# A change to a kernel

A Trainium2 kernel in Tile. Each change is traced through the code before it is run; then its result is given, and at the end why.

## The inputs

The reference program's inputs, by name, type and shape:

~~~text
x: float32 [32, 64, 256]
ctx_2048: float32 [32, 64, 256]
L0_attn_Wq: float32 [256, 256]
L0_attn_bq: float32 [256]
L0_attn_Wk: float32 [256, 256]
L0_attn_bk: float32 [256]
L0_attn_Wv: float32 [256, 256]
L0_attn_bv: float32 [256]
L0_xattn_W_q: float32 [64, 64]
L0_xattn_W_k: float32 [64, 64]
L0_xattn_W_v: float32 [64, 64]
L0_xattn_W_o: float32 [64, 64]
L0_ffn_gate_kernel: float32 [256, 8]
L0_ffn_w0_kernel: float32 [8, 256, 512]
L0_ffn_w1_kernel: float32 [8, 256, 512]
L0_ffn_wo_kernel: float32 [8, 512, 256]
~~~

## The kernel

This version passes the check below.

~~~python
from contextlib import ExitStack
import concourse.bass as bass
import concourse.tile as tile
from concourse import mybir
from concourse.masks import make_identity
from concourse._compat import with_exitstack
F32 = mybir.dt.float32
AF = mybir.ActivationFunctionType
ALU = mybir.AluOpType
AX = mybir.AxisListType
PSUM = bass.MemoryType.PSUM
P = 128
C = 256
S = 64
HD = 16
NE = 8
MLP = 512
EPS = 1e-5
NEG = -1.0e9
MASK0, HM16, HM32, LOWER, NCONST = 0, 128, 136, 140, 204
@with_exitstack
def kernel_body(
    ctx: ExitStack,
    tc: tile.TileContext,
    x: bass.AP,
    cx: bass.AP,
    wqkv: bass.AP,
    bqk: bass.AP,
    bv: bass.AP,
    wx: bass.AP,
    gate: bass.AP,
    w0: bass.AP,
    w1: bass.AP,
    wo: bass.AP,
    consts: bass.AP,
    out: bass.AP,
):
    nc = tc.nc
    NT = x.shape[0]
    NTILE = NT // P
    LEAD = 4
    DONE = object()
    TPC = 2
    NCHUNK = NTILE // TPC
    CT = TPC * P
    NB = 4
    BT = NT // NB
    TPB = BT // P
    NX = C // 8
    keep = ctx.enter_context(tc.tile_pool(name="keep", bufs=1))
    wexp = ctx.enter_context(tc.tile_pool(name="wexp", bufs=2))
    ident = keep.tile([P, P], F32, tag="ident", name="ident")
    make_identity(nc, ident)
    mhalf = keep.tile([P, TPC], F32, tag="mhalf", name="mhalf")
    nc.gpsimd.memset(mhalf, -0.5)
    cst = keep.tile([P, NCONST], F32, tag="cst", name="cst")
    w_sb = keep.tile([P, 2, 3, C], F32, tag="w_sb", name="w_sb")
    bqk_sb = keep.tile([P, 2, 2], F32, tag="bqk_sb", name="bqk_sb")
    bq4 = keep.tile([P, 2], F32, tag="bq4", name="bq4")
    bv_sb = keep.tile([P, C], F32, tag="bv_sb", name="bv_sb")
    wx_sb = keep.tile([P, 4, P], F32, tag="wx_sb", name="wx_sb")
    gate_sb = keep.tile([P, 2, NE], F32, tag="gate_sb", name="gate_sb")
    xr = [
        keep.tile([P, C], F32, tag=f"xr{t}", name=f"xr{t}") for t in range(NTILE)
    ]
    xnT3 = [
        keep.tile([P, 2, BT], F32, tag=f"xnT3_{b}", name=f"xnT3_{b}") for b in range(NB)
    ]
    comb = [
        keep.tile([P, TPC, NE], F32, tag=f"comb{c}", name=f"comb{c}")
        for c in range(NCHUNK)
    ]
    x_v = x.rearrange("(c t p) d -> c p t d", p=P, t=TPC)
    cx_v = cx.rearrange("(c t p) d -> c p t d", p=P, t=TPC)
    out_v = out.rearrange("(t p) d -> t p d", p=P)
    def load_expert(e):
        w0e = wexp.tile([P, 2, MLP], F32, tag="w0e", name=f"w0e{e}")
        w1e = wexp.tile([P, 2, MLP], F32, tag="w1e", name=f"w1e{e}")
        woe = wexp.tile([P, MLP // P, C], F32, tag="woe", name=f"woe{e}")
        nc.sync.dma_start(w0e, w0[e].rearrange("(k p) m -> p k m", p=P))
        nc.sync.dma_start(w1e, w1[e].rearrange("(k p) m -> p k m", p=P))
        nc.sync.dma_start(woe, wo[e].rearrange("(k p) d -> p k d", p=P))
        return w0e, w1e, woe
    experts = {}
    with tc.tile_pool(name="io", bufs=6) as io, tc.tile_pool(
        name="pa", bufs=2
    ) as pa, tc.tile_pool(name="blk", bufs=1) as blk, tc.tile_pool(
        name="sm", bufs=4
    ) as sm, tc.tile_pool(name="ps_b", bufs=2, space=PSUM) as ps_b, tc.tile_pool(
        name="ps_s", bufs=4, space=PSUM
    ) as ps_s:
        NV = 5
        v1 = [
            blk.tile([P, 2, 8, 2, HD + 1], F32, tag=f"v1_{i}", name=f"v1_{i}")
            for i in range(NV)
        ]
        v2 = [
            blk.tile([P, 2, 4, 2, NX + 1], F32, tag=f"v2_{i}", name=f"v2_{i}")
            for i in range(NV)
        ]
        for v, n in [(v, HD) for v in v1] + [(v, NX) for v in v2]:
            nc.gpsimd.memset(v, 0.0)
            for a in range(2):
                rows = slice(S * a, S * a + S)
                for b in range(2):
                    nc.gpsimd.memset(v[rows, b, :, a, n : n + 1], 1.0)
        def load_chunk(c):
            x_sb = io.tile([P, TPC, C], F32, tag="x_sb", name=f"x_sb{c}")
            nc.sync.dma_start(x_sb, x_v[c])
            cx_sb = io.tile([P, TPC, C], F32, tag="cx_sb", name=f"cx_sb{c}")
            nc.sync.dma_start(cx_sb, cx_v[c])
            return x_sb, cx_sb
        nc.gpsimd.memset(wx_sb, 0.0)
        loaded, projected, logits = {0: load_chunk(0)}, {}, {}
        nc.sync.dma_start(w_sb, wqkv.rearrange("(k p) w o -> p k w o", p=P))
        nc.sync.dma_start(bqk_sb, bqk)
        nc.sync.dma_start(bv_sb, bv.to_broadcast([P, C]))
        nc.sync.dma_start(cst, consts)
        for b in range(2):
            rows = slice(S * b, S * b + S)
            nc.sync.dma_start(wx_sb[rows, :, rows], wx)
        nc.sync.dma_start(gate_sb, gate.rearrange("(k p) e -> p k e", p=P))
        nc.vector.tensor_scalar_mul(bq4, bqk_sb[:, 0, :], 0.25)
        mask = cst[:, MASK0:HM16].rearrange("p (o k) -> p o k", o=2)
        hm16 = cst[:, HM16:HM32]
        hm32 = cst[:, HM32:LOWER]
        lower = cst[:, LOWER:NCONST].rearrange("p (e f) -> p e f", e=NE)
        def layernorm(ins, outs, tag):
            n = len(ins)
            mv = sm.tile([P, n, 2], F32, tag=f"mv{n}", name=f"mv_{tag}")
            for i, t in enumerate(ins):
                st = sm.tile([P, 6], F32, tag="st", name=f"st_{tag}_{i}")
                nc.vector.bn_stats(st, t)
                nc.vector.bn_aggr(mv[:, i, :], st)
            ve = sm.tile([P, n], F32, tag=f"ve{n}", name=f"ve_{tag}")
            nc.vector.tensor_scalar_add(ve, mv[:, :, 1], EPS)
            rs = sm.tile([P, n], F32, tag=f"rs{n}", name=f"rs_{tag}")
            nc.gpsimd.tensor_tensor(rs, ve, mhalf[:, :n], ALU.pow)
            for i, (t, o) in enumerate(zip(ins, outs)):
                nc.vector.tensor_scalar(
                    o, t, mv[:, i, 0:1], rs[:, i : i + 1], ALU.subtract, ALU.mult
                )
        def transposed(src, dst, tag):
            pt = ps_s.tile([P, 512], F32, tag="s", name=f"ptr_{tag}")
            for k in range(2):
                nc.tensor.transpose(
                    pt[:, k * P : k * P + P], src[:, k * P : k * P + P], ident
                )
            nc.scalar.copy(dst, pt[:, : 2 * P].rearrange("p (k t) -> p k t", k=2))
        def project(c):
            if c not in loaded:
                loaded[c] = load_chunk(c)
            x_sb, _ = loaded[c]
            xn = pa.tile([P, TPC, C], F32, tag="xn", name=f"xn{c}")
            layernorm(
                [x_sb[:, t, :] for t in range(TPC)],
                [xn[:, t, :] for t in range(TPC)],
                f"a{c}",
            )
            yield
            xnT = pa.tile([P, 2, CT], F32, tag="xnT", name=f"xnT{c}", bufs=3)
            for t in range(TPC):
                transposed(xn[:, t, :], xnT[:, :, t * P : t * P + P], f"a{c}_{t}")
            yield
            qT = pa.tile([P, 2, CT], F32, tag="qT", name=f"qT{c}", bufs=3)
            kT = pa.tile([P, 2, CT], F32, tag="kT", name=f"kT{c}", bufs=3)
            projected[c] = xnT, qT, kT
            for w in range(2):
                pq = ps_s.tile([P, 2, CT], F32, tag="s", name=f"pq_{c}_{w}")
                for o in range(2):
                    for k in range(2):
                        nc.tensor.matmul(
                            pq[:, o, :],
                            w_sb[:, k, w, o * P : o * P + P],
                            xnT[:, k, :],
                            start=k == 0,
                            stop=k == 1,
                        )
                    if w == 0:
                        nc.scalar.activation(
                            qT[:, o, :],
                            pq[:, o, :],
                            AF.Identity,
                            bias=bq4[:, o : o + 1],
                            scale=0.25,
                        )
                    else:
                        nc.scalar.activation(
                            kT[:, o, :],
                            pq[:, o, :],
                            AF.Identity,
                            bias=bqk_sb[:, 1, o : o + 1],
                        )
        def self_attention(n):
            c, t = divmod(n, TPC)
            xnT, qT, kT = projected[c]
            cols = slice(t * P, t * P + P)
            v = v1[n % NV]
            pv = ps_s.tile([P, 2, P], F32, tag="s", name=f"pv{n}")
            for b in range(2):
                for a in range(2):
                    for k in range(2):
                        nc.tensor.matmul(
                            pv[S * a : S * a + S, b, :],
                            xnT[:, k, t * P + S * b : t * P + S * b + S],
                            w_sb[:, k, 2, a * P : a * P + P],
                            start=k == 0,
                            stop=k == 1,
                        )
            for a in range(2):
                rows = slice(S * a, S * a + S)
                nc.vector.tensor_tensor(
                    v[rows, :, :, a, 0:HD],
                    pv[rows].rearrange("p b (h d) -> p b h d", d=HD),
                    bv_sb[rows, a * P : a * P + P]
                    .rearrange("p (h d) -> p h d", d=HD)
                    .unsqueeze(1)
                    .to_broadcast([S, 2, 8, HD]),
                    ALU.add,
                )
            kb = pa.tile([P, 2, 2, 8, S], F32, tag="kb", name=f"kb{n}")
            for o in range(2):
                nc.gpsimd.tensor_tensor(
                    kb[:, o],
                    kT[:, o, cols]
                    .rearrange("p (b k) -> p b k", b=2)
                    .unsqueeze(2)
                    .to_broadcast([P, 2, 8, S]),
                    hm16.unsqueeze(1).unsqueeze(3).to_broadcast([P, 2, 8, S]),
                    ALU.mult,
                )
            yield
            psc = ps_b.tile([P, 2, 8, S], F32, tag="b", name=f"psc{n}")
            for o in range(2):
                for b in range(2):
                    nc.tensor.matmul(
                        psc[S * b : S * b + S, o, :, :],
                        qT[:, o, t * P + S * b : t * P + S * b + S],
                        kb[:, o, b],
                        start=True,
                        stop=True,
                    )
            pr = pa.tile([P, 16, S], F32, tag="pr", name=f"pr{n}")
            nc.vector.tensor_tensor(
                pr.rearrange("p (o h) k -> p o h k", o=2),
                psc,
                mask.unsqueeze(2).to_broadcast([P, 2, 8, S]),
                ALU.add,
            )
            mx = sm.tile([P, 16], F32, tag="mx", name=f"mx{n}")
            nc.vector.tensor_reduce(mx, pr, AX.X, ALU.max)
            nc.gpsimd.tensor_tensor(
                pr, pr, mx.unsqueeze(2).to_broadcast([P, 16, S]), ALU.subtract
            )
            nc.scalar.activation(pr, pr, AF.Exp)
            yield
            prf = pr.rearrange("p h k -> p (h k)")
            ppt = ps_b.tile([P, 8, P], F32, tag="b", name=f"ppt{n}")
            for h in range(8):
                nc.tensor.transpose(ppt[:, h, :], prf[:, h * P : h * P + P], ident)
            pt = pa.tile([P, 8, P], F32, tag="pt", name=f"pt{n}")
            nc.scalar.copy(pt, ppt)
            yield
            po = ps_s.tile([P, 8, 2, HD + 1], F32, tag="s", name=f"po{n}")
            for h in range(8):
                for b in range(2):
                    nc.tensor.matmul(
                        po[S * b : S * b + S, h],
                        pt[:, h, S * b : S * b + S],
                        v[:, b, h],
                        start=True,
                        stop=True,
                    )
            pof = po.rearrange("p h a d -> p (h a) d")
            rd = sm.tile([P, 16], F32, tag="rd", name=f"rd{n}")
            nc.vector.reciprocal(rd, pof[:, :, HD])
            at = pa.tile([P, 16, HD], F32, tag="at", name=f"at{n}")
            nc.vector.tensor_tensor(
                at,
                pof[:, :, 0:HD],
                rd.unsqueeze(2).to_broadcast([P, 16, HD]),
                ALU.mult,
            )
            nc.gpsimd.tensor_tensor(
                xr[n], loaded[c][0][:, t, :], at.rearrange("p h d -> p (h d)"), ALU.add
            )
        def cross_attention(n):
            c, t = divmod(n, TPC)
            ctxt = loaded[c][1][:, t, :]
            v = v2[n % NV]
            xn2 = pa.tile([P, C], F32, tag="xn2", name=f"xn2_{n}", bufs=6)
            layernorm([xr[n]], [xn2], f"b{n}")
            yield
            pqk = ps_s.tile([P, 2, 2, P], F32, tag="s", name=f"pqk{n}")
            for w, src in ((1, ctxt), (0, xn2)):
                for k in range(2):
                    nc.tensor.matmul(
                        pqk[:, w, k, :],
                        src[:, k * P : k * P + P],
                        wx_sb[:, w, :],
                        start=True,
                        stop=True,
                    )
            qT2 = pa.tile([P, 2, P], F32, tag="qT2", name=f"qT2_{n}")
            nc.scalar.copy(qT2, pqk[:, 0])
            kb2 = pa.tile([P, 2, 2, 4, S], F32, tag="kb2", name=f"kb2_{n}")
            nc.vector.tensor_tensor(
                kb2.rearrange("p k b h e -> p (k b) h e"),
                pqk[:, 1]
                .rearrange("p k (b e) -> p (k b) e", b=2)
                .unsqueeze(2)
                .to_broadcast([P, 4, 4, S]),
                hm32.unsqueeze(1).unsqueeze(3).to_broadcast([P, 4, 4, S]),
                ALU.mult,
            )
            pv2 = ps_s.tile([P, 2, 4, NX], F32, tag="s", name=f"pv2_{n}")
            ctx_h = ctxt.rearrange("p (h a d) -> p a h d", a=2, d=NX)
            for b in range(2):
                for a in range(2):
                    nc.tensor.matmul(
                        pv2[S * a : S * a + S, b],
                        wx_sb[:, 2, S * b : S * b + S],
                        ctx_h[:, a],
                        start=True,
                        stop=True,
                    )
            for a in range(2):
                rows = slice(S * a, S * a + S)
                nc.scalar.copy(v[rows, :, :, a, 0:NX], pv2[rows])
            yield
            psc = ps_s.tile([P, 2, 4, S], F32, tag="s", name=f"psc2_{n}")
            for k in range(2):
                for b in range(2):
                    nc.tensor.matmul(
                        psc[S * b : S * b + S, k],
                        qT2[:, k, S * b : S * b + S],
                        kb2[:, k, b],
                        start=True,
                        stop=True,
                    )
            pscf = psc.rearrange("p k h e -> p (k h) e")
            mx = sm.tile([P, 8], F32, tag="mx2", name=f"mx2_{n}")
            nc.vector.tensor_reduce(mx, pscf, AX.X, ALU.max)
            pr = pa.tile([P, 8, S], F32, tag="pr2", name=f"pr2_{n}")
            nc.vector.tensor_tensor(
                pr, pscf, mx.unsqueeze(2).to_broadcast([P, 8, S]), ALU.subtract
            )
            nc.scalar.activation(pr, pr, AF.Exp, scale=float(NX) ** -0.5)
            yield
            prf = pr.rearrange("p h e -> p (h e)")
            ppt = ps_s.tile([P, 4, P], F32, tag="s", name=f"ppt2_{n}")
            for h in range(4):
                nc.tensor.transpose(ppt[:, h, :], prf[:, h * P : h * P + P], ident)
            pt = pa.tile([P, 4, P], F32, tag="pt2", name=f"pt2_{n}")
            nc.scalar.copy(pt, ppt)
            yield
            po = ps_s.tile([P, 4, 2, NX + 1], F32, tag="s", name=f"po2_{n}")
            for h in range(4):
                for b in range(2):
                    nc.tensor.matmul(
                        po[S * b : S * b + S, h],
                        pt[:, h, S * b : S * b + S],
                        v[:, b, h],
                        start=True,
                        stop=True,
                    )
            pof = po.rearrange("p h a d -> p (h a) d")
            rd = sm.tile([P, 8], F32, tag="rd2", name=f"rd2_{n}")
            nc.vector.reciprocal(rd, pof[:, :, NX])
            at = pa.tile([P, 8, NX], F32, tag="at2", name=f"at2_{n}")
            nc.vector.tensor_tensor(
                at, pof[:, :, 0:NX], rd.unsqueeze(2).to_broadcast([P, 8, NX]), ALU.mult
            )
            nc.gpsimd.tensor_tensor(
                xn2, xn2, at.rearrange("p h d -> p (h d)"), ALU.subtract
            )
            yield
            pw = ps_s.tile([P, C], F32, tag="s", name=f"pw{n}")
            nc.tensor.matmul(pw, wx_sb[:, 3, :], xn2, start=True, stop=True)
            nc.vector.tensor_tensor(xr[n], xr[n], pw, ALU.add)
        def gate_logits(n):
            c, t = divmod(n, TPC)
            xn3 = pa.tile([P, C], F32, tag="xn3", name=f"xn3_{n}")
            layernorm([xr[n]], [xn3], f"c{n}")
            yield
            b, at = n // TPB, n % TPB * P
            transposed(xn3, xnT3[b][:, :, at : at + P], f"c{n}")
            if t == 0:
                logits[c] = sm.tile([P, TPC, NE], F32, tag="lg", name=f"lg{c}")
            pg = ps_s.tile([P, NE], F32, tag="s", name=f"pg{n}")
            for k in range(2):
                nc.tensor.matmul(
                    pg,
                    xnT3[b][:, k, at : at + P],
                    gate_sb[:, k, :],
                    start=k == 0,
                    stop=k == 1,
                )
            nc.vector.tensor_copy(logits[c][:, t, :], pg)
        def route(c):
            lg = logits[c]
            full = [P, TPC, NE, NE]
            own = lg.unsqueeze(3).to_broadcast(full)
            other = lg.unsqueeze(2).to_broadcast(full)
            ahead = sm.tile(full, F32, tag="ahead", name=f"ahead{c}")
            tied = sm.tile(full, F32, tag="tied", name=f"tied{c}")
            nc.vector.tensor_tensor(tied, other, own, ALU.is_equal)
            nc.vector.tensor_tensor(
                tied, tied, lower.unsqueeze(1).to_broadcast(full), ALU.mult
            )
            nc.vector.tensor_tensor(ahead, other, own, ALU.is_gt)
            nc.vector.tensor_tensor(ahead, ahead, tied, ALU.add)
            rank = sm.tile([P, TPC, NE], F32, tag="rank", name=f"rank{c}")
            nc.vector.tensor_reduce(rank, ahead, AX.X, ALU.add)
            top = sm.tile([P, TPC], F32, tag="top", name=f"top{c}")
            nc.vector.tensor_reduce(top, lg, AX.X, ALU.max)
            wide = [P, TPC, NE]
            nc.vector.tensor_tensor(
                lg, lg, top.unsqueeze(2).to_broadcast(wide), ALU.subtract
            )
            nc.scalar.activation(lg, lg, AF.Exp)
            sel = sm.tile(wide, F32, tag="sel", name=f"sel{c}")
            nc.vector.scalar_tensor_tensor(sel, rank, 2.0, lg, ALU.is_lt, ALU.mult)
            den = sm.tile([P, TPC], F32, tag="den", name=f"den{c}")
            nc.vector.tensor_reduce(den, sel, AX.X, ALU.add)
            nc.vector.reciprocal(den, den)
            nc.vector.tensor_tensor(
                comb[c], sel, den.unsqueeze(2).to_broadcast(wide), ALU.mult
            )
        def tile_steps(n):
            yield from self_attention(n)
            yield
            yield from cross_attention(n)
            yield
            yield from gate_logits(n)
            if n % TPC == TPC - 1:
                yield
                route(n // TPC)
        active = []
        tick = 0
        while tick < NTILE + LEAD or active:
            c, late = divmod(tick, TPC)
            if late == 0 and c < NCHUNK:
                active.append(project(c))
                if 1 <= c <= 2:
                    experts[c - 1] = load_expert(c - 1)
            if 0 <= tick - LEAD < NTILE:
                active.append(tile_steps(tick - LEAD))
            active = [g for g in active if next(g, DONE) is not DONE]
            tick += 1
    with tc.tile_pool(name="inter", bufs=2) as ip, tc.tile_pool(
        name="sig", bufs=3
    ) as sp, tc.tile_pool(name="ps_h", bufs=2, space=PSUM) as ps_h, tc.tile_pool(
        name="ps_o", bufs=3, space=PSUM
    ) as ps_o:
        NM = MLP // P
        for e in range(NE):
            w0e, w1e, woe = experts[e] if e in experts else load_expert(e)
            for b in range(NB):
                it = ip.tile([P, NM, BT], F32, tag="it", name=f"it{e}_{b}")
                for m in range(NM):
                    h0 = ps_h.tile([P, BT], F32, tag="h0", name=f"h0_{e}_{b}_{m}")
                    h1 = ps_h.tile([P, BT], F32, tag="h1", name=f"h1_{e}_{b}_{m}")
                    for h, w in ((h0, w0e), (h1, w1e)):
                        for k in range(2):
                            nc.tensor.matmul(
                                h,
                                w[:, k, m * P : m * P + P],
                                xnT3[b][:, k, :],
                                start=k == 0,
                                stop=k == 1,
                            )
                    sg = sp.tile([P, BT], F32, tag="sg", name=f"sg{e}_{b}_{m}")
                    nc.scalar.activation(sg, h0, AF.Sigmoid)
                    nc.vector.tensor_tensor(sg, h0, sg, ALU.mult)
                    nc.vector.tensor_tensor(it[:, m, :], h1, sg, ALU.mult)
                for t in range(TPB):
                    n = b * TPB + t
                    po = ps_o.tile([P, C], F32, tag="o", name=f"eo{e}_{n}")
                    for m in range(NM):
                        nc.tensor.matmul(
                            po,
                            it[:, m, t * P : t * P + P],
                            woe[:, m, :],
                            start=m == 0,
                            stop=m == NM - 1,
                        )
                    nc.vector.scalar_tensor_tensor(
                        xr[n],
                        po,
                        comb[n // TPC][:, n % TPC, e : e + 1],
                        xr[n],
                        ALU.mult,
                        ALU.add,
                    )
                    if e == NE - 1:
                        nc.sync.dma_start(out_v[n], xr[n])
def _constants(np):
    pos = np.arange(S)
    kinds = []
    for shift in (0, 16):
        at = (pos - shift) % S
        seen = (at[:, None] // 32 == at[None, :] // 32) & (at[None, :] <= at[:, None])
        kinds.append(np.where(seen, 0.0, NEG))
    mask = np.tile(np.concatenate(kinds, 1), (2, 1))
    rows = np.arange(P)[:, None]
    hm16 = rows // 16 == np.arange(8)[None, :]
    hm32 = rows // 32 == np.arange(4)[None, :]
    lower = np.arange(NE)[None, :] < np.arange(NE)[:, None]
    lower = np.tile(lower.reshape(1, -1), (P, 1))
    return np.ascontiguousarray(
        np.concatenate([mask, hm16, hm32, lower], 1).astype(np.float32)
    )
_OUT = (32, 64, 256)
def kernel(**inputs):
    import numpy as np
    import concourse.bacc as bacc
    from concourse.bass_utils import run_bass_kernel_spmd
    i = {k: np.asarray(v) for k, v in inputs.items()}
    def by_parity(a):
        s = a.shape[:-1]
        a = a.reshape(*s, 8, 2, HD)
        return np.swapaxes(a, -3, -2).reshape(*s, C)
    wq, wk, wv = (i[f"L0_attn_W{n}"].T for n in "qkv")
    arrays = {
        "x": i["x"].reshape(-1, C),
        "cx": i["ctx_2048"].reshape(-1, C),
        "wqkv": np.stack([wq, wk, by_parity(wv)], 1),
        "bqk": np.stack(
            [i["L0_attn_bq"].reshape(2, P).T, i["L0_attn_bk"].reshape(2, P).T], 1
        ),
        "bv": by_parity(i["L0_attn_bv"].reshape(1, C)),
        "wx": np.stack([i[f"L0_xattn_W_{n}"].T for n in "qkvo"], 1),
        "gate": i["L0_ffn_gate_kernel"],
        "w0": i["L0_ffn_w0_kernel"],
        "w1": i["L0_ffn_w1_kernel"],
        "wo": i["L0_ffn_wo_kernel"],
        "consts": _constants(np),
    }
    nc = bacc.Bacc("TRN2", target_bir_lowering=False, num_devices=1)
    feed, args = {}, []
    for name, a in arrays.items():
        a = np.ascontiguousarray(a)
        feed[f"in_{name}"] = a
        args.append(
            nc.dram_tensor(
                f"in_{name}", a.shape, mybir.dt.from_np(a.dtype), kind="ExternalInput"
            ).ap()
        )
    rows = _OUT[0] * _OUT[1]
    args.append(nc.dram_tensor("out_0", (rows, C), F32, kind="ExternalOutput").ap())
    with tile.TileContext(nc) as tc:
        kernel_body(tc, *args)
    r = run_bass_kernel_spmd(nc, [feed], core_ids=[0])
    return r.results[0]["out_0"].reshape(_OUT)
~~~

## The check

Each version is built for the chip and then run in the instruction-level simulator with its race detector on. The run must end, and the outputs must be finite and agree with the reference within bounds. A version can fail by a data race, a semaphore race, a deadlock, NaN or inf, wrong values, a read of memory that it has not written, or a refusal by the build. The simulator fills memory that was never written with NaN and refuses most reads of bytes that still belong to an earlier tile. Tile gives a tile its slot at its first write; tiles of one tag take their slots in the order in which the code first writes them, while other ready work may be reordered; a deadlock over slots is found when the kernel is built.

## Change 1, to the kernel above

~~~diff
--- before.py
+++ after.py
@@ -5,6 +5,10 @@
 from concourse.masks import make_identity
 from concourse._compat import with_exitstack
 F32 = mybir.dt.float32
+F32R = mybir.dt.float32r
+BF16 = mybir.dt.bfloat16
+I32 = mybir.dt.int32
+U32 = mybir.dt.uint32
 AF = mybir.ActivationFunctionType
 ALU = mybir.AluOpType
 AX = mybir.AxisListType
@@ -17,7 +21,12 @@
 MLP = 512
 EPS = 1e-5
 NEG = -1.0e9
-MASK0, HM16, HM32, LOWER, NCONST = 0, 128, 136, 140, 204
+CAP = 640
+ROW = 265
+WCOL, ICOL = 256, 264
+MASK0, HM16, HM32, IOTA, EBASE, TOKEN, TRASH, POS, NCONST = (
+    0, 128, 136, 140, 148, 156, 172, 188, 188 + (2048 - CAP) // 128
+)
 @with_exitstack
 def kernel_body(
     ctx: ExitStack,
@@ -43,12 +52,15 @@
     TPC = 2
     NCHUNK = NTILE // TPC
     CT = TPC * P
-    NB = 4
-    BT = NT // NB
-    TPB = BT // P
+    NB = CAP // P
+    NOV = (NT - CAP) // P
+    NM = MLP // P
     NX = C // 8
     keep = ctx.enter_context(tc.tile_pool(name="keep", bufs=1))
-    wexp = ctx.enter_context(tc.tile_pool(name="wexp", bufs=2))
+    wraw = ctx.enter_context(tc.tile_pool(name="wraw", bufs=1))
+    wexp = {}
+    wexp[0] = ctx.enter_context(tc.tile_pool(name="wexp", bufs=1))
+    xs = nc.dram_tensor("routed_rows", (NE * NT, ROW), F32, kind="Internal").ap()
     ident = keep.tile([P, P], F32, tag="ident", name="ident")
     make_identity(nc, ident)
     mhalf = keep.tile([P, TPC], F32, tag="mhalf", name="mhalf")
@@ -60,27 +72,48 @@
     bv_sb = keep.tile([P, C], F32, tag="bv_sb", name="bv_sb")
     wx_sb = keep.tile([P, 4, P], F32, tag="wx_sb", name="wx_sb")
     gate_sb = keep.tile([P, 2, NE], F32, tag="gate_sb", name="gate_sb")
-    xr = [
-        keep.tile([P, C], F32, tag=f"xr{t}", name=f"xr{t}") for t in range(NTILE)
-    ]
-    xnT3 = [
-        keep.tile([P, 2, BT], F32, tag=f"xnT3_{b}", name=f"xnT3_{b}") for b in range(NB)
-    ]
-    comb = [
-        keep.tile([P, TPC, NE], F32, tag=f"comb{c}", name=f"comb{c}")
-        for c in range(NCHUNK)
-    ]
+    xr = {}
+    cum = [keep.tile([P, NE], BF16, tag=f"cum{i}", name=f"cum{i}") for i in range(2)]
+    tri = keep.tile([P, P], BF16, tag="tri", name="tri")
+    ones = keep.tile([P, P], BF16, tag="ones", name="ones")
+    count = keep.tile([P, NE], F32, tag="count", name="count")
+    beyond = keep.tile([P, 1], I32, tag="beyond", name="beyond")
+    pad = wraw.tile([P, NB, ROW], F32, tag="w0", name="pad")
     x_v = x.rearrange("(c t p) d -> c p t d", p=P, t=TPC)
     cx_v = cx.rearrange("(c t p) d -> c p t d", p=P, t=TPC)
     out_v = out.rearrange("(t p) d -> t p d", p=P)
+    def scatter(dst, index, src, group, **kw):
+        i = nc.gpsimd.indirect_dma_start(
+            out=dst,
+            out_offset=bass.IndirectOffsetOnAxis(ap=index, axis=0),
+            in_=src,
+            in_offset=None,
+            **kw,
+        ).ins
+        tc.declare_no_dep(i, group=group, reason="distinct rows")
+        tc.add_to_no_dep_group(group, i)
+    def split(hi, lo, src, low=None):
+        nc.scalar.copy(hi, src)
+        (low or nc.vector).tensor_tensor(lo, src, hi.bitcast(F32), ALU.subtract)
+    def load_raw(e):
+        raw = [
+            wraw.tile([P, 2, MLP], F32, tag="w0", name=f"w0_{e}"),
+            wraw.tile([P, 2, MLP], F32, tag="w1", name=f"w1_{e}"),
+            wraw.tile([P, NM, C], F32, tag="wo", name=f"wo_{e}"),
+        ]
+        for t, w in zip(raw, (w0, w1, wo)):
+            nc.sync.dma_start(t, w[e].rearrange("(k p) m -> p k m", p=P))
+        return raw
     def load_expert(e):
-        w0e = wexp.tile([P, 2, MLP], F32, tag="w0e", name=f"w0e{e}")
-        w1e = wexp.tile([P, 2, MLP], F32, tag="w1e", name=f"w1e{e}")
-        woe = wexp.tile([P, MLP // P, C], F32, tag="woe", name=f"woe{e}")
-        nc.sync.dma_start(w0e, w0[e].rearrange("(k p) m -> p k m", p=P))
-        nc.sync.dma_start(w1e, w1[e].rearrange("(k p) m -> p k m", p=P))
-        nc.sync.dma_start(woe, wo[e].rearrange("(k p) d -> p k d", p=P))
-        return w0e, w1e, woe
+        parts = []
+        for n, raw in zip(("w0", "w1", "wo"), load_raw(e)):
+            hl = [
+                wexp[e % 2].tile(list(raw.shape), F32R, tag=f"{n}{i}", name=f"{n}{i}_{e}")
+                for i in "hl"
+            ]
+            split(*hl, raw)
+            parts.append(hl)
+        return parts
     experts = {}
     with tc.tile_pool(name="io", bufs=6) as io, tc.tile_pool(
         name="pa", bufs=2
@@ -101,9 +134,9 @@
         for v, n in [(v, HD) for v in v1] + [(v, NX) for v in v2]:
             nc.gpsimd.memset(v, 0.0)
             for a in range(2):
-                rows = slice(S * a, S * a + S)
+                part = slice(S * a, S * a + S)
                 for b in range(2):
-                    nc.gpsimd.memset(v[rows, b, :, a, n : n + 1], 1.0)
+                    nc.gpsimd.memset(v[part, b, :, a, n : n + 1], 1.0)
         def load_chunk(c):
             x_sb = io.tile([P, TPC, C], F32, tag="x_sb", name=f"x_sb{c}")
             nc.sync.dma_start(x_sb, x_v[c])
@@ -111,20 +144,35 @@
             nc.sync.dma_start(cx_sb, cx_v[c])
             return x_sb, cx_sb
         nc.gpsimd.memset(wx_sb, 0.0)
-        loaded, projected, logits = {0: load_chunk(0)}, {}, {}
+        loaded, projected, logits, rows = {0: load_chunk(0)}, {}, {}, {}
         nc.sync.dma_start(w_sb, wqkv.rearrange("(k p) w o -> p k w o", p=P))
         nc.sync.dma_start(bqk_sb, bqk)
         nc.sync.dma_start(bv_sb, bv.to_broadcast([P, C]))
         nc.sync.dma_start(cst, consts)
         for b in range(2):
-            rows = slice(S * b, S * b + S)
-            nc.sync.dma_start(wx_sb[rows, :, rows], wx)
+            part = slice(S * b, S * b + S)
+            nc.sync.dma_start(wx_sb[part, :, part], wx)
         nc.sync.dma_start(gate_sb, gate.rearrange("(k p) e -> p k e", p=P))
         nc.vector.tensor_scalar_mul(bq4, bqk_sb[:, 0, :], 0.25)
         mask = cst[:, MASK0:HM16].rearrange("p (o k) -> p o k", o=2)
         hm16 = cst[:, HM16:HM32]
-        hm32 = cst[:, HM32:LOWER]
-        lower = cst[:, LOWER:NCONST].rearrange("p (e f) -> p e f", e=NE)
+        hm32 = cst[:, HM32:IOTA]
+        iota = cst[:, IOTA:EBASE]
+        ebase = cst[:, EBASE:TOKEN]
+        nc.gpsimd.memset(pad, 0.0)
+        nc.gpsimd.memset(cum[0], 0.0)
+        nc.gpsimd.memset(ones, 1.0)
+        nc.gpsimd.memset(tri, 1.0)
+        nc.gpsimd.affine_select(
+            out=tri, in_=tri, pattern=[[1, P]], compare_op=ALU.is_gt,
+            fill=0.0, base=0, channel_multiplier=-1,
+        )
+        nc.sync.dma_start(out_v[NTILE : NTILE + NB].rearrange("b p d -> p b d"), pad[:, :, :C])
+        nc.vector.tensor_copy(pad[:, :, ICOL], cst[:, TRASH : TRASH + NB])
+        for e in range(NE):
+            nc.sync.dma_start(
+                xs[e * NT : e * NT + CAP].rearrange("(b p) d -> p b d", p=P), pad
+            )
         def layernorm(ins, outs, tag):
             n = len(ins)
             mv = sm.tile([P, n, 2], F32, tag=f"mv{n}", name=f"mv_{tag}")
@@ -208,11 +256,11 @@
                             stop=k == 1,
                         )
             for a in range(2):
-                rows = slice(S * a, S * a + S)
+                part = slice(S * a, S * a + S)
                 nc.vector.tensor_tensor(
-                    v[rows, :, :, a, 0:HD],
-                    pv[rows].rearrange("p b (h d) -> p b h d", d=HD),
-                    bv_sb[rows, a * P : a * P + P]
+                    v[part, :, :, a, 0:HD],
+                    pv[part].rearrange("p b (h d) -> p b h d", d=HD),
+                    bv_sb[part, a * P : a * P + P]
                     .rearrange("p (h d) -> p h d", d=HD)
                     .unsqueeze(1)
                     .to_broadcast([S, 2, 8, HD]),
@@ -281,6 +329,7 @@
                 rd.unsqueeze(2).to_broadcast([P, 16, HD]),
                 ALU.mult,
             )
+            xr[n] = pa.tile([P, C], F32, tag="xr", name=f"xr{n}", bufs=11)
             nc.gpsimd.tensor_tensor(
                 xr[n], loaded[c][0][:, t, :], at.rearrange("p h d -> p (h d)"), ALU.add
             )
@@ -325,8 +374,8 @@
                         stop=True,
                     )
             for a in range(2):
-                rows = slice(S * a, S * a + S)
-                nc.scalar.copy(v[rows, :, :, a, 0:NX], pv2[rows])
+                part = slice(S * a, S * a + S)
+                nc.scalar.copy(v[part, :, :, a, 0:NX], pv2[part])
             yield
             psc = ps_s.tile([P, 2, 4, S], F32, tag="s", name=f"psc2_{n}")
             for k in range(2):
@@ -380,53 +429,83 @@
             nc.vector.tensor_tensor(xr[n], xr[n], pw, ALU.add)
         def gate_logits(n):
             c, t = divmod(n, TPC)
-            xn3 = pa.tile([P, C], F32, tag="xn3", name=f"xn3_{n}")
+            nc.sync.dma_start(out_v[n], xr[n])
+            if t == 0:
+                rows[c] = pa.tile([P, TPC, ROW], F32, tag="rows", name=f"rows{c}", bufs=3)
+                logits[c] = sm.tile([P, TPC, NE], F32, tag="lg", name=f"lg{c}")
+            xn3 = rows[c][:, t, :C]
             layernorm([xr[n]], [xn3], f"c{n}")
             yield
-            b, at = n // TPB, n % TPB * P
-            transposed(xn3, xnT3[b][:, :, at : at + P], f"c{n}")
-            if t == 0:
-                logits[c] = sm.tile([P, TPC, NE], F32, tag="lg", name=f"lg{c}")
+            xnT3 = pa.tile([P, 2, P], F32, tag="xnT3", name=f"xnT3_{n}")
+            transposed(xn3, xnT3, f"c{n}")
             pg = ps_s.tile([P, NE], F32, tag="s", name=f"pg{n}")
             for k in range(2):
                 nc.tensor.matmul(
-                    pg,
-                    xnT3[b][:, k, at : at + P],
-                    gate_sb[:, k, :],
-                    start=k == 0,
-                    stop=k == 1,
+                    pg, xnT3[:, k, :], gate_sb[:, k, :], start=k == 0, stop=k == 1
                 )
             nc.vector.tensor_copy(logits[c][:, t, :], pg)
         def route(c):
-            lg = logits[c]
-            full = [P, TPC, NE, NE]
-            own = lg.unsqueeze(3).to_broadcast(full)
-            other = lg.unsqueeze(2).to_broadcast(full)
-            ahead = sm.tile(full, F32, tag="ahead", name=f"ahead{c}")
-            tied = sm.tile(full, F32, tag="tied", name=f"tied{c}")
-            nc.vector.tensor_tensor(tied, other, own, ALU.is_equal)
-            nc.vector.tensor_tensor(
-                tied, tied, lower.unsqueeze(1).to_broadcast(full), ALU.mult
-            )
-            nc.vector.tensor_tensor(ahead, other, own, ALU.is_gt)
-            nc.vector.tensor_tensor(ahead, ahead, tied, ALU.add)
-            rank = sm.tile([P, TPC, NE], F32, tag="rank", name=f"rank{c}")
-            nc.vector.tensor_reduce(rank, ahead, AX.X, ALU.add)
-            top = sm.tile([P, TPC], F32, tag="top", name=f"top{c}")
-            nc.vector.tensor_reduce(top, lg, AX.X, ALU.max)
-            wide = [P, TPC, NE]
-            nc.vector.tensor_tensor(
-                lg, lg, top.unsqueeze(2).to_broadcast(wide), ALU.subtract
-            )
-            nc.scalar.activation(lg, lg, AF.Exp)
-            sel = sm.tile(wide, F32, tag="sel", name=f"sel{c}")
-            nc.vector.scalar_tensor_tensor(sel, rank, 2.0, lg, ALU.is_lt, ALU.mult)
+            lg, row = logits[c], rows[c]
+            top = sm.tile([P, TPC, NE], F32, tag="top", name=f"top{c}")
+            arg = sm.tile([P, TPC, NE], U32, tag="arg", name=f"arg{c}")
+            for t in range(TPC):
+                nc.vector.max(top[:, t, :], lg[:, t, :])
+                nc.vector.max_index(arg[:, t, :], top[:, t, :], lg[:, t, :])
+            argf = sm.tile([P, TPC, 2], F32, tag="argf", name=f"argf{c}")
+            nc.vector.tensor_copy(argf, arg[:, :, 0:2])
+            full = [P, TPC, 2, NE]
+            hot = sm.tile(full, F32, tag="hot", name=f"hot{c}")
+            for t in range(TPC):
+                nc.vector.tensor_tensor(
+                    hot[:, t],
+                    iota.unsqueeze(1).to_broadcast([P, 2, NE]),
+                    argf[:, t].unsqueeze(2).to_broadcast([P, 2, NE]),
+                    ALU.is_equal,
+                )
+            sel = sm.tile([P, TPC, NE], BF16, tag="sel", name=f"sel{c}")
+            nc.vector.tensor_tensor(sel, hot[:, :, 0], hot[:, :, 1], ALU.add)
+            pos = ps_s.tile([P, TPC, NE], F32, tag="s", name=f"pos{c}")
+            for t in range(TPC):
+                nc.tensor.matmul(pos[:, t], ones, cum[0], start=True, stop=False)
+                for u in range(t):
+                    nc.tensor.matmul(pos[:, t], ones, sel[:, u], start=False, stop=False)
+                nc.tensor.matmul(pos[:, t], tri, sel[:, t], start=False, stop=True)
+            place = sm.tile([P, TPC, NE], F32, tag="place", name=f"place{c}")
+            nc.vector.tensor_tensor(
+                place, pos, ebase.unsqueeze(1).to_broadcast([P, TPC, NE]), ALU.add
+            )
+            slot = sm.tile([P, TPC, 2], F32, tag="slot", name=f"slot{c}")
+            for t in range(TPC):
+                nc.gpsimd.tensor_tensor(cum[0], cum[0], sel[:, t], ALU.add)
+                at = sm.tile([P, 2, NE], F32, tag="at", name=f"at{c}_{t}")
+                nc.vector.tensor_tensor(
+                    at, hot[:, t], place[:, t].unsqueeze(1).to_broadcast([P, 2, NE]), ALU.mult
+                )
+                nc.vector.tensor_reduce(slot[:, t], at, AX.X, ALU.add)
+            sloti = sm.tile([P, TPC, 2], I32, tag="sloti", name=f"sloti{c}")
+            nc.vector.tensor_copy(sloti, slot)
+            w = sm.tile([P, TPC, 2], F32, tag="w", name=f"w{c}")
+            nc.vector.tensor_tensor(
+                w, top[:, :, 0:2], top[:, :, 0:1].to_broadcast([P, TPC, 2]), ALU.subtract
+            )
+            nc.scalar.activation(w, w, AF.Exp)
             den = sm.tile([P, TPC], F32, tag="den", name=f"den{c}")
-            nc.vector.tensor_reduce(den, sel, AX.X, ALU.add)
+            nc.vector.tensor_tensor(den, w[:, :, 0], w[:, :, 1], ALU.add)
             nc.vector.reciprocal(den, den)
             nc.vector.tensor_tensor(
-                comb[c], sel, den.unsqueeze(2).to_broadcast(wide), ALU.mult
-            )
+                w, w, den.unsqueeze(2).to_broadcast([P, TPC, 2]), ALU.mult
+            )
+            for t in range(TPC):
+                nc.vector.tensor_tensor(
+                    hot[:, t], hot[:, t], w[:, t].unsqueeze(2).to_broadcast([P, 2, NE]), ALU.mult
+                )
+            nc.vector.tensor_tensor(
+                row[:, :, WCOL : WCOL + NE], hot[:, :, 0], hot[:, :, 1], ALU.add
+            )
+            nc.vector.tensor_copy(row[:, :, ICOL], cst[:, TOKEN + c * TPC : TOKEN + c * TPC + TPC])
+            for t in range(TPC):
+                for k in range(2):
+                    scatter(xs, sloti[:, t, k : k + 1], row[:, t], "rows")
         def tile_steps(n):
             yield from self_attention(n)
             yield
@@ -442,59 +521,165 @@
             c, late = divmod(tick, TPC)
             if late == 0 and c < NCHUNK:
                 active.append(project(c))
-                if 1 <= c <= 2:
-                    experts[c - 1] = load_expert(c - 1)
+                if c == 2:
+                    experts[0] = load_expert(0)
             if 0 <= tick - LEAD < NTILE:
                 active.append(tile_steps(tick - LEAD))
             active = [g for g in active if next(g, DONE) is not DONE]
             tick += 1
-    with tc.tile_pool(name="inter", bufs=2) as ip, tc.tile_pool(
-        name="sig", bufs=3
-    ) as sp, tc.tile_pool(name="ps_h", bufs=2, space=PSUM) as ps_h, tc.tile_pool(
-        name="ps_o", bufs=3, space=PSUM
-    ) as ps_o:
-        NM = MLP // P
+        pc = ps_s.tile([P, NE], F32, tag="s", name="pc")
+        nc.tensor.matmul(pc, ones, cum[0], start=True, stop=True)
+        nc.vector.tensor_copy(count, pc)
+        most = keep.tile([P, 1], F32, tag="most", name="most")
+        nc.vector.tensor_reduce(most, count, AX.X, ALU.max)
+        nc.vector.tensor_scalar(most, most, float(P - 1 - CAP), 0.0, ALU.add, ALU.max)
+        nc.vector.tensor_copy(beyond, most)
+        nc.vector.tensor_single_scalar(beyond, beyond, 7, op=ALU.arith_shift_right)
+    def swiglu(h0, h1, width, dst):
+        sg = sp.tile([P, width], F32, tag="sg", name="sg")
+        nc.scalar.activation(sg, h0, AF.Sigmoid)
+        nc.vector.tensor_tensor(sg, h0, sg, ALU.mult)
+        nc.vector.tensor_tensor(dst, h1, sg, ALU.mult)
+    with tc.tile_pool(name="xg", bufs=2) as xp, tc.tile_pool(
+        name="inter", bufs=2
+    ) as ip, tc.tile_pool(name="sig", bufs=3) as sp, tc.tile_pool(
+        name="ps_t", bufs=2, space=PSUM
+    ) as ps_t, tc.tile_pool(name="ps_h", bufs=2, space=PSUM) as ps_h, tc.tile_pool(
+        name="ps_o", bufs=2, space=PSUM
+    ) as ps_o, tc.tile_pool(name="wexp1", bufs=1) as wexp[1]:
+        NH = 2
+        W = CAP // NH
+        def fetch(e):
+            xg = xp.tile([P, NB, ROW], F32, tag="xg", name=f"xg{e}")
+            nc.sync.dma_start(
+                xg, xs[e * NT : e * NT + CAP].rearrange("(b p) d -> p b d", p=P)
+            )
+            ids = xp.tile([P, NB], I32, tag="ids", name=f"ids{e}")
+            nc.vector.tensor_copy(ids, xg[:, :, ICOL])
+            return xg, ids
+        def turn(e, xg):
+            xh = xp.tile([P, 2, CAP], F32R, tag="xh", name=f"xh{e}")
+            xl = xp.tile([P, 2, CAP], F32R, tag="xl", name=f"xl{e}")
+            for b in range(NB):
+                pt = ps_t.tile([P, 2, P], F32, tag="t", name=f"pt{e}_{b}")
+                for k in range(2):
+                    nc.tensor.transpose(pt[:, k], xg[:, b, k * P : k * P + P], ident)
+                at = slice(b * P, b * P + P)
+                split(xh[:, :, at], xl[:, :, at], pt)
+            return xh, xl
+        weights = {0: experts[0]}
+        got = {0: fetch(0)}
+        turned = {0: turn(0, got[0][0])}
         for e in range(NE):
-            w0e, w1e, woe = experts[e] if e in experts else load_expert(e)
+            if e + 1 < NE:
+                weights[e + 1] = load_expert(e + 1)
+                got[e + 1] = fetch(e + 1)
+            (w0h, w0l), (w1h, w1l), (woh, wol) = weights.pop(e)
+            xh, xl = turned.pop(e)
+            xg, ids = got.pop(e)
+            ith = ip.tile([P, NM, CAP], F32R, tag="ith", name=f"ith{e}")
+            itl = ip.tile([P, NM, CAP], F32R, tag="itl", name=f"itl{e}")
+            for c in range(NH):
+                at = slice(c * W, c * W + W)
+                for m in range(NM):
+                    of = slice(m * P, m * P + P)
+                    h0 = ps_h.tile([P, W], F32, tag="h0", name=f"h0_{e}_{c}_{m}")
+                    h1 = ps_h.tile([P, W], F32, tag="h1", name=f"h1_{e}_{c}_{m}")
+                    for h, wh, wl in ((h0, w0h, w0l), (h1, w1h, w1l)):
+                        terms = [
+                            (k, a, b) for k in range(2) for a, b in ((wh, xh), (wh, xl), (wl, xh))
+                        ]
+                        for i, (k, a, b) in enumerate(terms):
+                            nc.tensor.matmul(
+                                h, a[:, k, of], b[:, k, at], start=i == 0, stop=i == len(terms) - 1
+                            )
+                    it = sp.tile([P, W], F32, tag="it", name=f"it{e}_{c}_{m}")
+                    swiglu(h0, h1, W, it)
+                    split(ith[:, m, at], itl[:, m, at], it, nc.gpsimd)
+            if e + 1 < NE:
+                turned[e + 1] = turn(e + 1, got[e + 1][0])
             for b in range(NB):
-                it = ip.tile([P, NM, BT], F32, tag="it", name=f"it{e}_{b}")
-                for m in range(NM):
-                    h0 = ps_h.tile([P, BT], F32, tag="h0", name=f"h0_{e}_{b}_{m}")
-                    h1 = ps_h.tile([P, BT], F32, tag="h1", name=f"h1_{e}_{b}_{m}")
-                    for h, w in ((h0, w0e), (h1, w1e)):
+                at = slice(b * P, b * P + P)
+                po = ps_o.tile([P, C], F32, tag="o", name=f"po{e}_{b}")
+                terms = [
+                    (m, a, w) for m in range(NM) for a, w in ((ith, woh), (ith, wol), (itl, woh))
+                ]
+                for i, (m, a, w) in enumerate(terms):
+                    nc.tensor.matmul(
+                        po, a[:, m, at], w[:, m, :], start=i == 0, stop=i == len(terms) - 1
+                    )
+                y = sp.tile([P, C], F32, tag="y", name=f"y{e}_{b}", bufs=6)
+                nc.vector.tensor_scalar_mul(y, po, xg[:, b, WCOL + e : WCOL + e + 1])
+                scatter(out, ids[:, b : b + 1], y, f"out{e}", compute_op=ALU.add)
+    with tc.tile_pool(name="more", bufs=2) as mp, tc.tile_pool(
+        name="sig2", bufs=2
+    ) as sp, tc.tile_pool(name="ps_m", bufs=1, space=PSUM) as ps_m:
+        place = mp.tile([P, NE, NOV], F32, tag="place", name="place", bufs=1)
+        real = mp.tile([P, NE, NOV], F32, tag="real", name="real", bufs=1)
+        index = mp.tile([P, NE, NOV], I32, tag="index", name="index", bufs=1)
+        nth = cst[:, POS : POS + NOV]
+        for e in range(NE):
+            own = count[:, e : e + 1].to_broadcast([P, NOV])
+            nc.vector.tensor_tensor(real[:, e], nth, own, ALU.is_lt)
+            nc.vector.tensor_tensor(place[:, e], nth, own, ALU.min)
+            nc.vector.tensor_tensor(place[:, e], place[:, e], real[:, e], ALU.mult)
+            nc.vector.tensor_scalar_add(place[:, e], place[:, e], float(e * NT))
+        nc.vector.tensor_copy(index, place)
+        n = nc.values_load(beyond[:1, :1], min_val=0, max_val=NOV)
+        with tc.For_i(0, n, 1) as i:
+            for e in range(NE):
+                raw0, raw1, rawo = load_raw(e)
+                ix = mp.tile([P, 1], I32, tag="ix", name="ix")
+                nc.vector.tensor_copy(ix, index[:, e, bass.ds(i, 1)])
+                ok = mp.tile([P, 1], F32, tag="ok", name="ok")
+                nc.vector.tensor_copy(ok, real[:, e, bass.ds(i, 1)])
+                xg = mp.tile([P, ROW], F32, tag="xg", name="xg")
+                nc.gpsimd.indirect_dma_start(
+                    out=xg,
+                    out_offset=None,
+                    in_=xs,
+                    in_offset=bass.IndirectOffsetOnAxis(ap=ix[:, :1], axis=0),
+                )
+                weight = mp.tile([P, 1], F32, tag="weight", name="weight")
+                nc.vector.tensor_tensor(weight, ok, xg[:, WCOL + e : WCOL + e + 1], ALU.mult)
+                spare = cst[:, TRASH : TRASH + 1]
+                idf = mp.tile([P, 1], F32, tag="idf", name="idf")
+                nc.vector.tensor_tensor(idf, xg[:, ICOL : ICOL + 1], spare, ALU.subtract)
+                nc.vector.tensor_tensor(idf, idf, ok, ALU.mult)
+                nc.vector.tensor_tensor(idf, idf, spare, ALU.add)
+                ids = mp.tile([P, 1], I32, tag="ids", name="ids")
+                nc.vector.tensor_copy(ids, idf)
+                xt = mp.tile([P, 2, P], F32, tag="xt", name="xt")
+                pt = ps_m.tile([P, 2, P], F32, tag="t", name="pt")
+                for k in range(2):
+                    nc.tensor.transpose(pt[:, k], xg[:, k * P : k * P + P], ident)
+                nc.scalar.copy(xt, pt)
+                it = mp.tile([P, NM, P], F32, tag="it", name="it")
+                h0 = ps_m.tile([P, NM, P], F32, tag="h0", name="h0")
+                h1 = ps_m.tile([P, NM, P], F32, tag="h1", name="h1")
+                for h, w in ((h0, raw0), (h1, raw1)):
+                    for m in range(NM):
                         for k in range(2):
                             nc.tensor.matmul(
-                                h,
-                                w[:, k, m * P : m * P + P],
-                                xnT3[b][:, k, :],
-                                start=k == 0,
-                                stop=k == 1,
+                                h[:, m], w[:, k, m * P : m * P + P], xt[:, k],
+                                start=k == 0, stop=k == 1,
                             )
-                    sg = sp.tile([P, BT], F32, tag="sg", name=f"sg{e}_{b}_{m}")
-                    nc.scalar.activation(sg, h0, AF.Sigmoid)
-                    nc.vector.tensor_tensor(sg, h0, sg, ALU.mult)
-                    nc.vector.tensor_tensor(it[:, m, :], h1, sg, ALU.mult)
-                for t in range(TPB):
-                    n = b * TPB + t
-                    po = ps_o.tile([P, C], F32, tag="o", name=f"eo{e}_{n}")
-                    for m in range(NM):
-                        nc.tensor.matmul(
-                            po,
-                            it[:, m, t * P : t * P + P],
-                            woe[:, m, :],
-                            start=m == 0,
-                            stop=m == NM - 1,
-                        )
-                    nc.vector.scalar_tensor_tensor(
-                        xr[n],
-                        po,
-                        comb[n // TPC][:, n % TPC, e : e + 1],
-                        xr[n],
-                        ALU.mult,
-                        ALU.add,
+                flat = "p m t -> p (m t)"
+                swiglu(h0.rearrange(flat), h1.rearrange(flat), NM * P, it.rearrange(flat))
+                po = ps_m.tile([P, C], F32, tag="o", name="po")
+                for m in range(NM):
+                    nc.tensor.matmul(
+                        po, it[:, m], rawo[:, m, :], start=m == 0, stop=m == NM - 1
                     )
-                    if e == NE - 1:
-                        nc.sync.dma_start(out_v[n], xr[n])
+                y = mp.tile([P, C], F32, tag="y", name="y")
+                nc.vector.tensor_scalar_mul(y, po, weight)
+                nc.gpsimd.indirect_dma_start(
+                    out=out,
+                    out_offset=bass.IndirectOffsetOnAxis(ap=ids[:, :1], axis=0),
+                    in_=y,
+                    in_offset=None,
+                    compute_op=ALU.add,
+                )
 def _constants(np):
     pos = np.arange(S)
     kinds = []
@@ -506,11 +691,12 @@
     rows = np.arange(P)[:, None]
     hm16 = rows // 16 == np.arange(8)[None, :]
     hm32 = rows // 32 == np.arange(4)[None, :]
-    lower = np.arange(NE)[None, :] < np.arange(NE)[:, None]
-    lower = np.tile(lower.reshape(1, -1), (P, 1))
-    return np.ascontiguousarray(
-        np.concatenate([mask, hm16, hm32, lower], 1).astype(np.float32)
-    )
+    iota = np.tile(np.arange(NE), (P, 1))
+    token = rows + P * np.arange(16)[None, :]
+    spare = 2048 + token
+    nth = CAP + rows + P * np.arange((2048 - CAP) // P)[None, :]
+    parts = [mask, hm16, hm32, iota, 2048 * iota, token, spare, nth]
+    return np.ascontiguousarray(np.concatenate(parts, 1).astype(np.float32))
 _OUT = (32, 64, 256)
 def kernel(**inputs):
     import numpy as np
@@ -548,8 +734,8 @@
             ).ap()
         )
     rows = _OUT[0] * _OUT[1]
-    args.append(nc.dram_tensor("out_0", (rows, C), F32, kind="ExternalOutput").ap())
+    args.append(nc.dram_tensor("out_0", (rows + CAP, C), F32, kind="ExternalOutput").ap())
     with tile.TileContext(nc) as tc:
         kernel_body(tc, *args)
     r = run_bass_kernel_spmd(nc, [feed], core_ids=[0])
-    return r.results[0]["out_0"].reshape(_OUT)
+    return r.results[0]["out_0"][:rows].reshape(_OUT)
~~~

### Trace

1. The diff in order.
 - Constants: CAP 640, ROW 265, WCOL 256, ICOL 264, and a new `cst` column map.
 - Setup: NB=5, NOV=11; pool `wraw` (bufs=1), one-buffer `wexp[0]`, DRAM `xs` (16384×265). `xr`, `xnT3` and `comb` leave `keep`; `cum`, `tri`, `ones`, `count`, `beyond` and `pad` arrive.
 - Helpers `scatter`, `split`, `load_raw`, and a new `load_expert`.
 - Rename `rows` to `part`; zeroing of the spare `out` rows and filling of `xs`.
 - `xr[n]` in `pa` (bufs=11), `rows{c}` (bufs=3), small `xnT3`.
 - `route` rewritten with max, max_index, a prefix count and scatters to `xs`.
 - Expert phase on CAP gathered rows in F32R high and low parts, with accumulating scatters to `out`.
 - A dynamic overflow loop; a longer `out`, sliced on the host.

2. Constants. The parts are 128+8+4+8+8+16+16+11 = 199 columns. The map gives IOTA 140, EBASE 148, TOKEN 156, TRASH 172, POS 188, NCONST 199. `token` for tile n is p+128n, and `c * TPC` selects the right pair. `spare` starts at 2048. The widths agree.

3. Is `pad` complete before it is read? `nc.gpsimd.memset(pad, 0.0)` covers all 5×265 values. The DMA to `out_v[NTILE : NTILE + NB]` reads zeros; `out` has 2688 rows, thus 21 tiles, and 16:21 is in bounds. Then column 264 gets 2048+p+128b, and eight DMAs fill rows e·2048 to e·2048+639. `w0_0` shares tag `w0` but is first written at c==2, after every reader of `pad` is emitted. The slot is the larger 5300 bytes. No order is inverted.

4. Prefix count. `affine_select` keeps 1 where j−p > 0, so `tri[p,j]` is 1 for p<j. The product gives at j the selections strictly before j. For c=0,t=0: zero `cum` plus tri·sel0. For t=1: `cum`, then ones·sel0, then tri·sel1. `cum[0]` changes only after these matmuls are emitted, by sel0 and sel1. For c=7 it holds at most 14 per partition before the route, 16 at the end, exact in bf16. Does the second `start=True` harm `pos[:,0]`? The Trainium skill's PSUM page says `first_mm` clears bits over the bank, not data, and the t=0 group has ended. The values stand.

5. Slot values. `hot` compares expert indices 0..7 with the first two max indices. `place` adds 2048e, and the reduction over eight entries leaves one place, at most 16383, exact in fp32. The two choices lie in different experts; tokens of one expert have different counts. So xs rows are distinct across all 32 scatters. `max` works on exactly eight values. `sel` sums two one-hots. Every row column is written before its scatter: 0..255 by layernorm, 256..263 by weights, 264 by token.

6. Does `scatter` remove a needed edge? The group "rows" names only the scatters; the filling DMAs and the later `fetch` are outside it, so their overlap on `xs` remains tracked. The exemption is declared after the instruction is created; the body of `declare_no_dep` is not printed. In "out{e}" real slots name distinct tokens and an empty slot j names 2048+j, so one expert has 640 distinct rows. Another expert may repeat rows, but its group has another name, so the edge remains. The Trainium skill's DMA page warns that two accumulates of the same bytes need a semaphore wait; distinct rows within a group and tracked edges between groups meet this.

7. Does `out` hold its base before addition? `nc.sync.dma_start(out_v[n], xr[n])` follows the cross-attention addition into `xr[n]`, and expert scatters follow in code. Spare rows hold zero. Padding rows compute finite zeros times weight 0, so no NaN arises.

8. Lives in the first phase. `xr[n]` appears at the last stage of self-attention. The sixth stage of cross-attention and the gate layernorm follow within about seven ticks. One tile starts per tick, so about eight live against 11. `rows` opens every two ticks and lives until the route, about two or three ticks after, against three. `lg` has four. Later code never needs to release an older tile in a circle: the older generator is stepped first.

9. SBUF, first phase. `keep` is about 11.3 KB, `wraw` 13.5, `wexp[0]` 24.6, `io` 24.6, `pa` about 103.7, `blk` 21.4, `sm` about 4.4: near 203.5 KB. The limit is about 213 KB (208 KiB). The margin exceeds 5 KiB. Phase two is near 160 KB. PSUM in phase two is ps_t 2, ps_h 2×2, ps_o 2, eight banks; `ps_m` uses four. First phase stays at 4+4.

10. Expert phase. At e=0, weights(0) sit in `wexp[0]`, and load_expert(1) writes `wexp[1]`. At e=1 load_expert(2) writes `wexp[0]` after all expert 0 matmuls are emitted. At e=7 nothing loads. Can `turn(e+1)` stall? Its two buffers hold e and e+1, and e−1 is finished. `got` has the same spacing. h0 is 320×4=1280 bytes, one bank. Blocks 0..4 are covered by halves 0..319 and 320..639 before the `po` loop.

11. Operands of `split`. ScalarE copies from SBUF or PSUM to F32R; the subtraction takes one PSUM input on VectorE. The GpSimd form uses `it`, which is SBUF. Both matmul sides are F32R. Omitting low×low costs a tiny product. Gate logits stay plain F32, so routing keeps its precision.

12. Overflow. `beyond` is max(0, most+127−640)>>7: most 640 gives 0, 641 gives 1, 2048 gives 11. Unreal entries read row e·2048, which was filled, and write to spare row 2048+p with weight 0. Thus no unwritten xs row is gathered. h0 in `ps_m` is 2048 bytes, one bank; its m groups finish in turn. Dynamic columns run 0..10 of 11. `load_raw` reuses names with an index already used earlier; whether the builder minds duplicate names is not shown.

13. Final count: `pc` sums the finished `cum[0]` over partitions; `count` is written in `keep` before the pools close. `swiglu` looks up `sp` when called, so it uses the open pool each time.

14. Weighing. No certain fault follows. The riskiest access is the unordered accumulating scatter into `out`; distinct slot and spare indices close it, with separate `f"out{e}"` groups between experts. Remaining doubt concerns the exemption helper and how the race detector views indirect rows. The forecast is a pass.

Verdict before the run: it passes the check (chance of passing: 75 in 100).

### Result

The version passed the check.

## Why change 1 passed

A near version deadlocked:

~~~text
DeadlockException: Deadlock detected!
Tile x_sb3_395 (needed by I-396, InstDMACopy from kernel.py::141) is waiting for a slot of tag 'x_sb' of pool 'io' (bufs=3); all of that tag's slots are held by x_sb0_164, x_sb1_230, x_sb2_291.
Tile cx_sb3_397 (needed by I-398, InstDMACopy from kernel.py::143) is waiting for a slot of tag 'cx_sb' of pool 'io' (bufs=3); all of that tag's slots are held by cx_sb0_166, cx_sb1_232, cx_sb2_293.
Tile w1h_2_3595 (needed by I-3597, InstTensorCopy from kernel.py::95) is waiting for a slot of tag 'w1h' of pool 'wexp' (bufs=2); all of that tag's slots are held by w1h_0_267, w1h_1_3286.
[cut]
~~~

From that version to this one:

~~~diff
--- before.py
+++ after.py
@@ -59,5 +59,6 @@
     keep = ctx.enter_context(tc.tile_pool(name="keep", bufs=1))
     wraw = ctx.enter_context(tc.tile_pool(name="wraw", bufs=1))
-    wexp = ctx.enter_context(tc.tile_pool(name="wexp", bufs=2))
+    wexp = {}
+    wexp[0] = ctx.enter_context(tc.tile_pool(name="wexp", bufs=1))
     xs = nc.dram_tensor("routed_rows", (NE * NT, ROW), F32, kind="Internal").ap()
     ident = keep.tile([P, P], F32, tag="ident", name="ident")
@@ -108,5 +109,5 @@
         for n, raw in zip(("w0", "w1", "wo"), load_raw(e)):
             hl = [
-                wexp.tile(list(raw.shape), F32R, tag=f"{n}{i}", name=f"{n}{i}_{e}")
+                wexp[e % 2].tile(list(raw.shape), F32R, tag=f"{n}{i}", name=f"{n}{i}_{e}")
                 for i in "hl"
             ]
@@ -115,5 +116,5 @@
         return parts
     experts = {}
-    with tc.tile_pool(name="io", bufs=3) as io, tc.tile_pool(
+    with tc.tile_pool(name="io", bufs=6) as io, tc.tile_pool(
         name="pa", bufs=2
     ) as pa, tc.tile_pool(name="blk", bufs=1) as blk, tc.tile_pool(
@@ -329,5 +330,5 @@
                 ALU.mult,
             )
-            xr[n] = pa.tile([P, C], F32, tag="xr", name=f"xr{n}", bufs=9)
+            xr[n] = pa.tile([P, C], F32, tag="xr", name=f"xr{n}", bufs=11)
             nc.gpsimd.tensor_tensor(
                 xr[n], loaded[c][0][:, t, :], at.rearrange("p h d -> p (h d)"), ALU.add
@@ -337,5 +338,5 @@
             ctxt = loaded[c][1][:, t, :]
             v = v2[n % NV]
-            xn2 = pa.tile([P, C], F32, tag="xn2", name=f"xn2_{n}", bufs=4)
+            xn2 = pa.tile([P, C], F32, tag="xn2", name=f"xn2_{n}", bufs=6)
             layernorm([xr[n]], [xn2], f"b{n}")
             yield
@@ -546,5 +547,5 @@
     ) as ps_t, tc.tile_pool(name="ps_h", bufs=2, space=PSUM) as ps_h, tc.tile_pool(
         name="ps_o", bufs=2, space=PSUM
-    ) as ps_o:
+    ) as ps_o, tc.tile_pool(name="wexp1", bufs=1) as wexp[1]:
         NH = 2
         W = CAP // NH
~~~

The place most easily broken is the load ring. Project(c) loads at tick 2c; tile n starts at tick n+4. Chunk 0's `x_sb` is last read by tile 1's `xr[n]` addition at tick 8, and its `cx_sb` by tile 1's `pv2` matmuls at tick 10. By then chunks 1 to 3 and 1 to 4 are loaded, so code order needs four and five buffers. `name="io", bufs=6` covers both.

With `bufs=3`, `x_sb3` at tick 6 needs `x_sb0`'s slot. At tick 7 `project(3)` places its transposes in tag `s`, before `po1` at tick 8. Those transposes need `x_sb3`, `po1` must follow them in the tag, and `x_sb0` is freed only after `po1`. The message names the two load waits; the link through tag `s` is likely, read from the code. The wait for `w1h_2` likely follows: `w1h_0` is released only by the expert phase.

Three more io buffers cost 12,288 bytes per partition. Leaving `wexp[1]` out of the first phase frees 24,576, which pays for them. The rule, first writes of one tag in code order, is the check's.

On a chip. No chip run of this version is shown, and a pass in the simulator leaves that open.

The trace in hindsight. No step decided it on the ring that mattered: step 8 counts `xr`, `rows` and `lg`, but neither `x_sb` nor `cx_sb`; step 9 counts `io` only as space.

Step 8, false in its reason, though its conclusion holds for this version: "Later code never needs to release an older tile in a circle: the older generator is stepped first". The near version steps generators in this same order and deadlocked; `project(3)` takes tag `s` at tick 7, ahead of `po1` at tick 8. Six buffers break that circle.

Step 6 rested on the unprinted `declare_no_dep`, step 12 on duplicate names. The pass settles both for this build and the simulator's race detector. Whether the input reached the overflow loop is not shown. The recounted totals of steps 2, 9 and 12 hold.

To carry over. When generators on a tick schedule share a PSUM tag, count each load ring from its load to its last reader, and check whether the stalled load's consumers stand before that reader in the shared tag.
